# A change to a kernel

A Trainium2 kernel in raw Bass. Each change is traced through the code before it is run; then its result is given, and at the end why.

## The inputs

The reference program's inputs, by name, type and shape:

~~~text
x: float32 [1, 4096, 512]
ctx_1024: float32 [1, 3202, 512]
L0_xattn_W_q: float32 [512, 128]
L0_xattn_W_k: float32 [512, 128]
L0_xattn_W_v: float32 [512, 128]
L0_xattn_W_o: float32 [128, 512]
L0_xattn_w1: float32 [512, 512]
L0_xattn_b1: float32 [512]
L0_xattn_w2: float32 [512, 512]
L0_xattn_b2: float32 [512]
L1_xattn_Wq: float32 [512, 512]
L1_xattn_Wkv: float32 [1024, 512]
L1_xattn_Wo: float32 [512, 512]
L1_xattn_bo: float32 [512]
L1_xattn_ln_q_g: float32 [512]
L1_xattn_ln_q_b: float32 [512]
L1_xattn_ln_kv_g: float32 [512]
L1_xattn_ln_kv_b: float32 [512]
L1_xattn_W1: float32 [2048, 512]
L1_xattn_b1: float32 [2048]
L1_xattn_W2: float32 [512, 2048]
L1_xattn_b2: float32 [512]
~~~

## The kernel

This version passes the check below. Parts that the changes do not touch are left out, as marked.

~~~python
from contextlib import ExitStack, contextmanager
import concourse.bass as bass
from concourse import mybir
F32 = mybir.dt.float32
F32R = mybir.dt.float32r
ALU = mybir.AluOpType
ACT = mybir.ActivationFunctionType
AX = mybir.AxisListType
P = 128
D = 512
KT = D // P
T = 4096
NB = 512
S = 3202
ST = -(-S // P)
SPAD = ST * P
LN_EPS = 1e-5
def f32(ap):
    return ap.bitcast(F32)
@contextmanager
def phase(nc, name):
    with ExitStack() as ctx:
        sems = []
        def sb(n, shape, dt):
            return ctx.enter_context(nc.sbuf_tensor(f"{name}_{n}", shape, dt))
        def ps(n, shape):
            return ctx.enter_context(nc.psum_tensor(f"{name}_{n}", shape, F32))
        def sem(n):
            sems.append(nc.alloc_semaphore(f"{name}_{n}"))
            return sems[-1]
        yield ctx, sb, ps, sem
    nc.clear_and_free_semaphores(sems)
    nc.all_engine_barrier()
# ... lines 34 to 36 left out
    for src, hi, lo in jobs:
# ... lines 38 to 43 left out
        hi_done, lo_done = sem("w_hi_done"), sem("w_lo_done")
        block = inner.enter_context(nc.Block())
        @block.sync
        def _(sp):
            for i, (src, _, _, w) in enumerate(pieces):
                if i >= 2:
                    sp.wait_ge(lo_done, i - 1)
                sp.dma_start(stage[:, i % 2, 0:w], src).then_inc(loaded[i % 2], 16)
        @block.scalar
        def _(act):
            for i, (_, hi, _, w) in enumerate(pieces):
                act.wait_ge(loaded[i % 2], 16 * (i // 2 + 1))
                act.activation(hi, stage[:, i % 2, 0:w], ACT.Copy).then_inc(hi_done, 1)
        @block.vector
        def _(dve):
            for i, (_, hi, lo, w) in enumerate(pieces):
                dve.wait_ge(loaded[i % 2], 16 * (i // 2 + 1))
                dve.wait_ge(hi_done, i + 1)
                dve.tensor_tensor(lo, stage[:, i % 2, 0:w], f32(hi), ALU.subtract).then_inc(lo_done, 1)
def rows(w, width):
    return [w[k * P:(k + 1) * P, 0:width] for k in range(w.shape[0] // P)]
def weight(nc, ctx, name, kt, width):
    hi = ctx.enter_context(nc.sbuf_tensor(f"{name}_hi", [P, kt, width], F32R))
    lo = ctx.enter_context(nc.sbuf_tensor(f"{name}_lo", [P, kt, width], F32R))
    return hi, lo
def weight_jobs(w, dram):
    return [(src, w[0][:, k, :], w[1][:, k, :]) for k, src in enumerate(rows(dram, dram.shape[1]))]
def project(nc, name, x, tokens, weights, outs, ln=None, places=None):
    RING = 4
    full, rest = divmod(tokens, NB)
    rest_pad = -(-rest // P) * P
    BLOCKS = full + (rest > 0)
# ... lines 76 to 78 left out
        for src, wname, kind, dst in outs:
# ... lines 80 to 85 left out
    R = len(products(NB))
    uses = [len(range(s, R, RING)) for s in range(RING)]
# ... lines 88 to 101 left out
        split_weights(nc, sem, name, [j for n, w in weights.items() for j in weight_jobs(W[n], w)])
# ... lines 103 to 114 left out
        prod = [ps(f"prod{i}", [P, NB]) for i in range(RING)]
        x_loaded = [sem(f"x_loaded{i}") for i in range(2)]
        const_loaded, consts_done = sem("const_loaded"), sem("consts_done")
        dve_steps, act_steps, stats_done = sem("dve_steps"), sem("act_steps"), sem("stats_done")
        prod_done = [sem(f"prod_done{i}") for i in range(RING)]
        hi_done = [sem(f"hi_done{i}") for i in range(RING)]
        lo_done = [sem(f"lo_done{i}") for i in range(RING)]
        stored = [sem(f"stored{i}") for i in range(RING)]
# ... lines 123 to 143 left out
        block = ctx.enter_context(nc.Block())
# ... lines 145 to 186 left out
            def split(n, j):
                w = width(n)[0]
                act.wait_ge(x_loaded[j], (n + 2 - j) * 8)
                if not isinstance(n, int) or n > 1:
                    act.wait_ge(prod_done[(R - 1) % RING], (n - 1) * uses[(R - 1) % RING])
                act.activation(raw[j][0][:, :, 0:w], xt[j][:, :, 0:w], ACT.Copy).then_inc(act_steps, 1)
# ... lines 193 to 230 left out
            def split(n, j):
                w, wp = width(n)
                if wp > w:
                    dve.wait_ge(prod_done[(R - 1) % RING], (n - 1) * uses[(R - 1) % RING])
                    for t in raw[j] + (normed[j] if ln is not None else ()):
                        dve.memset(f32(t[:, :, w:wp]), 0.0)
                dve.wait_ge(act_steps, n * NACT + XH)
                step(n, XL, dve.tensor_tensor(raw[j][1][:, :, 0:w], xt[j][:, :, 0:w], f32(raw[j][0][:, :, 0:w]),
                                              ALU.subtract), False)
# ... lines 240 to 322 left out
class Layout:
    def __init__(self, hd):
        self.hd = hd
# ... lines 326 to 351 left out
        for t in range(ST):
            more = 1 + extra.get(t, 0)
# ... lines 354 to 358 left out
    def chunk(self, c):
        half, at = (1 - c % 2, c // 2) if self.HALVES == 2 else (0, c)
        keys = min(self.COLS, S - half * self.COLS)
        wide = -(-keys // (2 * (self.CHUNKS // self.HALVES))) * 2
        return half, at * wide, min(wide, keys - at * wide)
class Item:
    def __init__(self, pair, k, qb, j, half, starts=False, next_k=None, next2_k=None, first=False, last=False,
# ... lines 366 to 370 left out
        self.use = self.h * (QB // 2) + half
        self.prev_use = self.use if j == 1 else self.use - 1
        self.next_use = self.use if j == 0 else self.use + 1
        self.prev_k = 1 - k if starts else k
        self.next_k = k if next_k is None else next_k
        self.next2_k = k if next2_k is None else next2_k
# ... lines 377 to 383 stand in the diff
    SIDE, SUMS, NBATCH = L.SIDE, L.SUMS, L.NBATCH
    APART = SUMS == 1
    PAIRS = H // 2
# ... lines 387 to 389 left out
    with phase(nc, name) as (ctx, sb, ps, sem):
# ... lines 391 to 398 left out
        if APART:
            ones = sb("ones", [P, 1], F32)
            added, total = sb("added", [P, 2, NB], F32), sb("total", [P, NB], F32)
        score = [ps(f"score{i}", [P, NB]) for i in range(3)]
        mscore = [ps(f"mscore{i}", [P, NB]) for i in range(UNIT_BANKS)]
        acc = ps("acc", [P, NB])
# ... lines 405 to 409 left out
        row_loaded = [sem(f"row_loaded{i}") for i in range(2)]
        filled = sem("filled")
        score_done, exp_done, pv_done = sem("score_done"), sem("exp_done"), sem("pv_done")
# ... lines 413 to 418 stand in the diff
            def pair(p, first, last):
                for kk in range(2):
                    final = last and kk == 1
# ... lines 422 to 444 left out
        for i in range(2):
            FILLS.append((vt[i][:], 0.0))
            for half in range(HALVES):
                at = half * ROWS + ROW // 32 * 32
# ... lines 449 to 459 left out
        block = ctx.enter_context(nc.Block())
        @block.sync
        def _(sp):
            def load_kv(h, kk):
                rows = bass.ds(h * hd, hd)
                for half in range(HALVES):
                    for i, part in enumerate((0, 1, 0)):
                        at = half * ROWS + i * hd
                        sp.dma_start(f32(kt[kk][at:at + hd, :]),
                                     k[part, rows, half * L.COLS:(half + 1) * L.COLS]).then_inc(k_loaded[kk], 16)
                sp.dma_start(vt[kk][:, :, 0:hd],
                             v[bass.ds(h, 1)].rearrange("o p t d -> p (o t) d")).then_inc(v_loaded[kk], 16)
            def load_q(tile, n, loaded):
                for half in range(HALVES):
                    for i, part in enumerate((0, 0, 1)):
                        at = half * ROWS + i * hd
                        sp.dma_start(f32(tile[at:at + hd, :]),
                                     q_items[bass.ds(n, 1), part].rearrange("o r c -> (o r) c")).then_inc(loaded, 16)
            def move_row(n, j, use):
                sp.wait_ge(neg_done, n + 1)
                sp.dma_start(row[j, :].rearrange("(p t) -> p t", p=P), f32(negmax[j][:])).then_inc(row_stored[j], 16)
                sp.wait_ge(row_stored[j], use * 16 + 16)
                for half in range(HALVES):
                    at = half * ROWS + ROW
                    sp.dma_start(f32(qt[j][at:at + 1, :]), row[j:j + 1, :]).then_inc(row_loaded[j], 16)
            def store(h, qb, j, n):
                sp.wait_ge(acc_copied, n + 1)
                cols = bass.ds(qb * NB, NB)
                for i in range(SIDE):
                    sp.dma_start(acc_out[i, bass.ds(h * hd, hd), cols],
                                 acc_sb[j][i * 32:i * 32 + hd, :]).then_inc(acc_stored[j], 16)
                for i in range(SUMS):
                    at = 3 * 32 if APART else i * 32 + hd
                    sp.dma_start(sums_out[i, bass.ds(h, 1), cols],
                                 acc_sb[j][at:at + 1, :]).then_inc(acc_stored[j], 16)
            sp.wait_ge(filled, NFILL)
            load_q(qm[0], 0, qm_loaded[0])
            load_kv(0, 0)
# ... lines 498 to 503 stand in the diff
                    if not it.first:
                        sp.wait_ge(score_done, it.n * ST)
                    load_q(qt[1 - it.j], it.n + 1, q_loaded[1 - it.j])
# ... lines 507 to 514 left out
                if it.starts_head and not it.first and not it.final_head:
                    load_kv(it.h + 1, 1 - it.k)
                if not it.last:
# ... lines 518 to 525 stand in the diff
                base = it.n * ADDS
                for i in range(1, 8):
                    pool.wait_ge(exp_done, it.n * ST + 3 * i + 3)
                    if i == 1:
                        if not it.first:
                            pool.wait_ge(add_done, base)
                        pool.tensor_tensor(added[:], prob[:, 1:3], prob[:, 4:6], ALU.add).then_inc(add_done, 1)
                    else:
                        pool.wait_ge(add_done, base + i - 1)
                        pool.tensor_tensor(added[:], added[:], prob[:, 3 * i + 1:3 * i + 3],
                                           ALU.add).then_inc(add_done, 1)
                pool.wait_ge(exp_done, it.n * ST + ST)
                pool.wait_ge(add_done, base + 7)
                pool.tensor_tensor(added[:, 0], added[:, 0], prob[:, 24], ALU.add).then_inc(add_done, 1)
                pool.tensor_tensor(added[0:LAST_KEYS, 1], added[0:LAST_KEYS, 1], prob[0:LAST_KEYS, 25],
                                   ALU.add).then_inc(add_done, 1)
# ... lines 542 to 544 left out
                pool.tensor_tensor(total[:], added[:, 0], added[:, 1], ALU.add).then_inc(add_done, 1)
        @block.scalar
        def _(act):
            def copy_acc(n, j, use):
                act.wait_ge(pv_done, n * NBATCH + NBATCH)
                act.wait_ge(acc_stored[j], use * STORED)
                act.activation(acc_sb[j][0:ACC_ROWS, :], acc[0:ACC_ROWS, :], ACT.Copy).then_inc(acc_copied, 1)
# ... lines 552 to 569 left out
        def _(dve):
            def maximum(n, j, use, u):
# ... lines 572 to 576 left out
                if u == UNITS - 1:
# ... lines 578 to 580 left out
                    dve.tensor_reduce(negmax[j][:], maxes[j][:], AX.X, ALU.max, negate=True).then_inc(neg_done, 1)
# ... lines 582 to 593 left out
            for it in items(dve):
                for t in range(ST):
                    for ahead, u in units_of(it, t):
                        if ahead == 1:
# ... lines 598 to 603 stand in the diff
                t, c = divmod(u, CHUNKS)
                if not (isinstance(n, int) and n == 0 and u < UNIT_BANKS):
                    pe.wait_ge(unit_read, n * UNITS + u - UNIT_BANKS + 1)
                half, at, wide = L.chunk(c)
                r = half * ROWS
                pe.matmul(mscore[u % UNIT_BANKS][:, 0:wide], qm[j][r:r + ROW, t:NB:NB // P],
                          kt[kk][r:r + ROW, at:at + wide], start=True, stop=True).then_inc(unit_done, 1)
            def scores(it, t):
                free = score_free(it, t)
                if free is not None:
                    pe.wait_ge(exp_done, free)
                half, i = L.key_tile(t)
                r = half * ROWS
                pe.matmul(score[SCORES[it.j][t]][:], kt[it.k][r:r + C, i * P:(i + 1) * P], qt[it.j][r:r + C, :],
                          start=True, stop=True).then_inc(score_done, 1)
            def weigh(n, kk, b):
# ... lines 620 to 622 left out
                for i in L.batches[b]:
                    for c, what in L.slots[i]:
                        after = [x for later in L.slots[i + 1:] for x, _ in later if x == c]
                        if isinstance(what, tuple):
                            if what[0] == "sum":
                                pe.wait_ge(add_done, n * ADDS + ADDS)
                            mm = pe.matmul(acc[c * 32:c * 32 + 1, :], ones[:],
# ... lines 630 to 632 left out
                        half, at = L.key_tile(what)
                        mm = pe.matmul(acc[c * 32:c * 32 + 32, :], vt[kk][:, half * (ST // HALVES) + at, :],
                                       prob[:, what], start=(i == 0), stop=not after)
                mm.then_inc(pv_done, 1)
# ... lines 637 to 653 left out
            for it in items(pe):
                for s in range(GROUPS):
# ... lines 656 to 662 left out
                    if s in L.at:
                        b, last = L.at[s]
# ... lines 665 to 670 left out
                if it.last:
                    for b, last in L.at.values():
                        if last:
                            weigh(it.n, it.k, b)
def blocks_of(eng):
    B = T // NB
    with eng.Fori(0, B // 2 - 1) as i:
        yield i * 2, 0, i, True, True
        yield i * 2 + 1, 1, i, True, True
    yield B - 2, 0, B // 2 - 1, True, False
    yield B - 1, 1, B // 2 - 1, False, False
# ... lines 682 to 924 stand in the diff
    SIDE = acc.shape[0]
    QH, QD = q.shape[0], q.shape[3]
    HEADS = P // QD
    spread = [t.rearrange("h (c t) -> (h c) t", c=P // H) for t in [sums[i] for i in range(SIDE)] + [recips]]
    with phase(nc, name) as (ctx, sb, ps, sem):
        WO, W1, W2 = weight(nc, ctx, f"{name}_wo", 1, D), weight(nc, ctx, f"{name}_w1", KT, D), weight(
            nc, ctx, f"{name}_w2", HT, D)
        WQ = weight(nc, ctx, f"{name}_wq", KT, D)
        bias1, bias2, gb = sb("bias1", [P, HT], F32), sb("bias2", [P, KT], F32), sb("gb", [P, 2, KT], F32)
        biasq, eps, inv_d = sb("biasq", [P, KT], F32), sb("eps", [P, 1], F32), sb("inv_d", [P, P], F32)
        total = sb("total", [P, SIDE, H * T // P], F32)
        part = sb("part", [P, SIDE + 1, NB], F32)
        oh, ol = sb("oh", [P, NB], F32R), sb("ol", [P, NB], F32R)
        xin, X = sb("xin", [P, KT, NB], F32), sb("X", [P, KT, NB], F32)
        xh, xl = sb("xh", [P, KT, NB], F32R), sb("xl", [P, KT, NB], F32R)
        h = [sb(f"h{i}", [P, NB], F32) for i in range(2)]
        hh, hl = sb("hh", [P, HT, NB], F32R), sb("hl", [P, HT, NB], F32R)
# ... lines 942 to 947 left out
        prod = [ps(f"prod{i}", [P, NB]) for i in range(KT)]
# ... lines 949 to 952 left out
        sums_loaded, const_loaded = sem("sums_loaded"), sem("const_loaded")
        w_loaded = {n: sem(f"{n}_loaded") for n in ("wo", "w1", "w2", "wq")}
        w_hi, w_lo = sem("w_hi"), sem("w_lo")
        consts_done, total_done, recip_done, recips_stored = (
            sem("consts_done"), sem("total_done"), sem("recip_done"), sem("recips_stored"))
        gained, biasq_made, biasq_done = sem("gained"), sem("biasq_made"), sem("biasq_done")
        acc_loaded, xin_loaded = sem("acc_loaded"), sem("xin_loaded")
        sum_done, o_done, oh_done, ol_done = sem("sum_done"), sem("o_done"), sem("oh_done"), sem("ol_done")
        a_done, x_done, xh_done, xl_done = sem("a_done"), sem("x_done"), sem("xh_done"), sem("xl_done")
        hid_done, h_done, hh_done, hl_done = sem("hid_done"), sem("h_done"), sem("hh_done"), sem("hl_done")
        c_done, y_done, y_stored = sem("c_done"), sem("y_done"), sem("y_stored")
# ... lines 964 to 969 left out
        LOAD = 16 * (SIDE + H)
        W_ORDER = ["wo", "w1", "w2", "wq"]
        block = ctx.enter_context(nc.Block())
        @block.sync
        def _(sp):
            def load_acc(n):
                for i in range(SIDE):
                    sp.dma_start(part[:, i], acc[i, :, n * NB:(n + 1) * NB]).then_inc(acc_loaded, 16)
            def load_recips(n):
                for i in range(H):
                    sp.dma_start(part[i * hd:(i + 1) * hd, SIDE],
                                 recips[i:i + 1, n * NB:(n + 1) * NB].broadcast_to([hd, NB])).then_inc(acc_loaded, 16)
# ... lines 982 to 1025 left out
            def split_o(n):
                act.wait_ge(o_done, n + 1)
                act.wait_ge(a_done, n * KT)
                act.activation(oh[:], part[:, 0], ACT.Copy).then_inc(oh_done, 1)
            def split_x(n):
                act.wait_ge(hid_done, n * HT)
                for k in range(KT):
                    act.wait_ge(x_done, n * KT + k + 1)
                    act.activation(xh[:, k], X[:, k], ACT.Copy).then_inc(xh_done, 1)
            def hidden(n, m):
                act.wait_ge(hid_done, n * HT + m + 1)
                act.wait_ge(hl_done, n * HT + m - 1 if n * HT + m > 1 else 0)
                act.activation(h[m % 2][:], prod[m][:], ACT.Relu, bias=bias1[:, m:m + 1]).then_inc(h_done, 1)
                act.wait_ge(h_done, n * HT + m + 1)
                act.wait_ge(c_done, n * KT)
                act.activation(hh[:, m], h[m % 2][:], ACT.Copy).then_inc(hh_done, 1)
# ... lines 1042 to 1092 left out
            def normalise(n):
                dve.wait_ge(acc_loaded, (n + 1) * LOAD)
                for s in range(1, SIDE):
                    dve.tensor_tensor(part[:, 0], part[:, 0], part[:, s], ALU.add).then_inc(sum_done, 1)
                    dve.wait_ge(sum_done, n * (SIDE - 1) + s)
                dve.tensor_tensor(part[:, 0], part[:, 0], part[:, SIDE], ALU.mult).then_inc(o_done, 1)
            def split_o(n):
                dve.wait_ge(oh_done, n + 1)
                dve.tensor_tensor(ol[:], part[:, 0], f32(oh[:]), ALU.subtract).then_inc(ol_done, 1)
            def add_x(n):
                dve.wait_ge(xin_loaded, 16 * (n + 1))
                for d in range(KT):
                    dve.wait_ge(a_done, n * KT + d + 1)
                    dve.tensor_tensor(X[:, d], prod[d][:], xin[:, d], ALU.add).then_inc(x_done, 1)
            def split_x(n):
                dve.wait_ge(xh_done, (n + 1) * KT)
                dve.tensor_tensor(xl[:], X[:], f32(xh[:]), ALU.subtract).then_inc(xl_done, 1)
            def split_hidden(n, m):
                dve.wait_ge(hh_done, n * HT + m + 1)
                dve.tensor_tensor(hl[:, m], h[m % 2][:], f32(hh[:, m]), ALU.subtract).then_inc(hl_done, 1)
            def finish(n, d):
                if d == 0:
                    dve.wait_ge(y_stored, 16 * n)
                dve.wait_ge(c_done, n * KT + d + 1)
                dve.scalar_tensor_tensor(y[:, d], prod[d][:], bias2[:, d:d + 1], X[:, d],
                                         ALU.add, ALU.add).then_inc(y_done, 1)
# ... lines 1119 to 1201 left out
        def _(pe):
# ... lines 1203 to 1209 left out
            def attended(n):
                pe.wait_ge(ol_done, n + 1)
                if n > 0:
                    pe.wait_ge(y_done, n * KT)
                for d in range(KT):
                    products(prod[d], WO, d, (lambda k: oh[:], lambda k: ol[:]), 1).then_inc(a_done, 1)
            def hidden(n):
                pe.wait_ge(xl_done, n + 1)
                if n == 0:
                    pe.wait_ge(w_lo, 2)
                for m in range(HT):
                    if n > 1:
                        pe.wait_ge(scaled_done, (n - 2) * KT + m + 1)
                    products(prod[m], W1, m, (lambda k: xh[:, k], lambda k: xl[:, k]), KT).then_inc(hid_done, 1)
# ... lines 1224 to 1252 left out
            mm.then_inc(biasq_made, 1)
            for n in range(BLOCKS + 1):
                if n < BLOCKS:
                    if n == 0:
                        pe.wait_ge(x_done, KT)
# ... lines 1258 to 1267 left out
                if n + 1 < BLOCKS:
                    attended(n + 1)
                if n > 0:
                    queries(n - 1)
                if n < BLOCKS:
# ... lines 1273 to 1276 left out
def build(nc, a, out):
    L0, L1 = (8, 16), (16, 32)
    def scratch(n, shape):
        return nc.dram_tensor(n, shape, F32).ap()
    q, k, v, acc, sums, recips = [], [], [], [], [], []
    for i, (H, hd) in enumerate((L0, L1)):
        q.append(scratch(f"q{i}", [H, QB, 2, hd, NB]))
        k.append(scratch(f"k{i}", [2, H * hd, SPAD]))
        v.append(scratch(f"v{i}", [H, P, ST, hd]))
# ... lines 1286 to 1292 stand in the diff
            {"k0": a["L0_xattn_W_k"], "v0": a["L0_xattn_W_v"], "k1": a["L1_xattn_Wkv"][:, 0:D], "v1": a["L1_xattn_Wkv"][:, D:2 * D]},
            [("raw", "k0", "rows", k[0]), ("raw", "v0", "heads", v[0]),
             ("ln", "k1", "rows", k[1]), ("ln", "v1", "heads", v[1])],
# ... lines 1296 to 1307 stand in the diff
    import numpy as np
    import concourse.bacc as bacc
    from concourse.bass_utils import run_bass_kernel_spmd
    nc = bacc.Bacc("TRN2", target_bir_lowering=False, num_devices=1)
    arrays, aps = {}, {}
    for name, value in inputs.items():
# ... lines 1314 to 1318 left out
        if name in TRANSPOSED or value.ndim == 1:
            a = a.T
        a = np.ascontiguousarray(a)
        arrays[f"in_{name}"] = a
        aps[name] = nc.dram_tensor(f"in_{name}", a.shape, mybir.dt.from_np(a.dtype), kind="ExternalInput").ap()
    out = nc.dram_tensor("out_t", (D, T), F32, kind="ExternalOutput").ap()
# ... lines 1325 to 1327 left out
~~~

## The check

Each version is built for the chip and then run in the instruction-level simulator with its race detector on. The run must end, and the outputs must be finite and agree with the reference within bounds. A version can fail by a data race, a semaphore race, a deadlock, NaN or inf, wrong values, a read of memory that it has not written, or a refusal by the build. The simulator fills memory that was never written with NaN and refuses most reads of bytes that still belong to an earlier tile. The race detector takes semaphore waits and drains, with what follows from them, as order. Queue order serves between TensorE's matmuls and transposes, except in the row-tile case below; on another engine it does not order a compute instruction's write after an earlier compute instruction's read, whatever the distance. It also counts as data races, when nothing orders them, two engines on one PSUM bank and 32-partition quadrant, reads included; two matmuls from different row tiles of one tiling mode into one bank and quadrant; and two Pool instructions in which different Q7 cores both read or both write the same 16 partitions, the cores being counted from each operand's start partition. A wait on an engine's compute instruction covers its earlier compute instructions. Most reads of SBUF or PSUM bytes last written under another tensor's name are refused, padding included.

## Change 1, to the kernel above

~~~diff
--- before.py
+++ after.py
@@ -377,7 +377,7 @@
         self.starts_head, self.opens_next = starts, next2_k is not None and next_k is None
         self.first, self.last = first, last
 ADDS = 10
-def attention(nc, name, H, hd, q, k, v, row, acc_out, sums_out):
+def attention(nc, name, H, hd, q, k, v, row, acc_out, sums_out, weights=(), keep=()):
     SCALE = float(hd) ** -0.5
     L = Layout(hd)
     ROWS, HALVES, C, ROW = L.ROWS, L.HALVES, L.C, L.data
@@ -413,6 +413,7 @@
         unit_done, unit_read, neg_done = sem("unit_done"), sem("unit_read"), sem("neg_done")
         add_done, acc_copied = sem("add_done"), sem("acc_copied")
         acc_stored = [sem(f"acc_stored{i}") for i in range(2)]
+        w_loaded, w_hi, w_lo, w_kept = sem("w_loaded"), sem("w_hi"), sem("w_lo"), sem("w_kept")
         LOADS = 16 * 3 * HALVES
         STORED = 16 * (SIDE + SUMS)
         def items(eng):
@@ -498,6 +499,8 @@
             load_q(qm[1], 1, qm_loaded[1])
             load_q(qt[0], 0, q_loaded[0])
             load_kv(1, 1)
+            for dram, whole, _, _ in weights:
+                sp.dma_start(whole, dram).then_inc(w_loaded, 16)
             move_row(0, 0, 0)
             for it in items(sp):
                 if not it.last:
@@ -518,8 +521,12 @@
                     move_row(it.n + 1, 1 - it.j, it.next_use)
                 if it.last:
                     store(it.h, it.qb, it.j, it.n)
+            for to, half in keep:
+                sp.wait_ge(w_lo, len(weights))
+                sp.dma_start(to, f32(half)).then_inc(w_kept, 16)
             for j in range(2):
                 sp.wait_ge(acc_stored[j], H * (QB // 2) * STORED)
+            sp.wait_ge(w_kept, 16 * len(keep))
         @block.gpsimd
         def _(pool):
             for it in items(pool) if APART else ():
@@ -598,6 +605,14 @@
                             maximum(it.n + 1, 1 - it.j, it.next_use, u)
                         else:
                             maximum(it.n + 2, it.j, it.use + 1, u)
+            if weights:
+                dve.wait_ge(w_loaded, 16 * len(weights))
+            for i, (_, whole, hi, lo) in enumerate(weights):
+                dve.tensor_copy(hi, whole).then_inc(w_hi, 1)
+                dve.wait_ge(w_hi, i + 1)
+                dve.tensor_tensor(lo, whole, f32(hi), ALU.subtract).then_inc(w_lo, 1)
+            if weights:
+                dve.wait_ge(w_lo, len(weights))
         @block.tensor
         def _(pe):
             def unit(n, j, kk, u):
@@ -682,243 +697,259 @@
 TERMS = ((0, 0), (0, 1), (1, 0))
 def feature_tiles(ap, n):
     return ap.rearrange("(k p) t -> p k t", p=P)[:, :, bass.ds(n * NB, NB)]
-def output_projection(nc, name, acc, sums, recips, x, wo, bo, out):
-    KO = wo.shape[0] // P
+def ending(nc, name, acc, sums, recips, x, wo_split, bo, W1, b1, func, w2, b2, out):
+    BLOCKS = T // NB
+    F = W1[0].shape[2]
+    FT = F // P
     H = sums.shape[1]
-    hd = wo.shape[0] // H
+    hd = D // H
     HT = P // hd
-    SIDE, SUMS = acc.shape[0], sums.shape[0]
-    LOAD = 16 * (SIDE + H)
-    spread = [t.rearrange("h (c t) -> (h c) t", c=P // H) for t in [sums[i] for i in range(SUMS)] + [recips]]
+    SIDE = acc.shape[0]
+    assert sums.shape[0] == 1
+    W2_AT = [[2], [3]] + [[2 * m, 2 * m + 1] for m in range(2, FT // 2)] + [[]] * (FT // 2)
+    SUM_AT, HALF_AT, A_AT, ADD_AT = (1, 3, 5, 7), (2, 4, 6, 8), (10, 11, 12, 13), (11, 12, 13, 14)
+    spread = [t.rearrange("h (c t) -> (h c) t", c=P // H) for t in (sums[0], recips)]
     with phase(nc, name) as (ctx, sb, ps, sem):
-        WO = weight(nc, ctx, f"{name}_wo", KO, D)
-        split_weights(nc, sem, name, weight_jobs(WO, wo))
-        biaso = sb("biaso", [P, KT], F32)
-        part = [sb(f"part{i}", [P, SIDE + 1, KO, NB], F32) for i in range(2)]
-        total = sb("total", [P, SUMS, H * T // P], F32)
-        oh = [sb(f"oh{i}", [P, KO, NB], F32R) for i in range(2)]
-        ol = [sb(f"ol{i}", [P, KO, NB], F32R) for i in range(2)]
-        xin = [sb(f"xin{i}", [P, KT, NB], F32) for i in range(2)]
-        xout = [sb(f"xout{i}", [P, KT, NB], F32) for i in range(2)]
-        prod = [[ps(f"prod{i}{m}", [P, NB]) for m in range(KT)] for i in range(2)]
-        const_loaded, sums_loaded = sem("const_loaded"), sem("sums_loaded")
-        total_done, recip_done, recips_stored = sem("total_done"), sem("recip_done"), sem("recips_stored")
-        acc_loaded = [sem(f"acc_loaded{i}") for i in range(2)]
-        x_loaded = [sem(f"x_loaded{i}") for i in range(2)]
-        stored = [sem(f"stored{i}") for i in range(2)]
-        sum_done, o_done, hi_done, lo_done = sem("sum_done"), sem("o_done"), sem("hi_done"), sem("lo_done")
-        prod_done, added = sem("prod_done"), [sem(f"added{i}") for i in range(2)]
-        block = ctx.enter_context(nc.Block())
-        @block.sync
-        def _(sp):
-            if bo is not None:
-                sp.dma_start(biaso[:], bo[:, :]).then_inc(const_loaded, 16)
-            def load_acc(n, j):
-                for i in range(SIDE):
-                    sp.dma_start(part[j][:, i], feature_tiles(acc[i], n)).then_inc(acc_loaded[j], 16)
-            def load_recips(n, j):
-                for h in range(H):
-                    at = h % HT * hd
-                    sp.dma_start(part[j][at:at + hd, SIDE, h // HT, :],
-                                 recips[h:h + 1, bass.ds(n * NB, NB)].broadcast_to([hd, NB])).then_inc(acc_loaded[j], 16)
-            def load_x(n, j):
-                sp.dma_start(xin[j][:], feature_tiles(x, n)).then_inc(x_loaded[j], 16)
-            for i in range(SUMS):
-                sp.dma_start(total[:, i], spread[i]).then_inc(sums_loaded, 16)
-            for j in range(2):
-                load_acc(j, j)
-                load_x(j, j)
-            sp.wait_ge(recip_done, 1)
-            sp.dma_start(spread[SUMS], total[:, 0]).then_inc(recips_stored, 16)
-            sp.wait_ge(recips_stored, 16)
-            for j in range(2):
-                load_recips(j, j)
-            for n, j, i, more, two in blocks_of(sp):
-                if two:
-                    sp.wait_ge(lo_done, n + 1)
-                    load_acc(n + 2, j)
-                    load_recips(n + 2, j)
-                sp.wait_ge(added[j], (i + 1) * KT)
-                if two:
-                    load_x(n + 2, j)
-                sp.dma_start(feature_tiles(out, n), xout[j][:]).then_inc(stored[j], 16)
-            for j in range(2):
-                sp.wait_ge(stored[j], T // NB // 2 * 16)
-        @block.vector
-        def _(dve):
-            def normalise(n, j, i):
-                dve.wait_ge(acc_loaded[j], i * LOAD + LOAD)
-                for s in range(1, SIDE):
-                    dve.tensor_tensor(part[j][:, 0], part[j][:, 0], part[j][:, s], ALU.add).then_inc(sum_done, 1)
-                    dve.wait_ge(sum_done, n * (SIDE - 1) + s)
-                dve.tensor_tensor(part[j][:, 0], part[j][:, 0], part[j][:, SIDE], ALU.mult).then_inc(o_done, 1)
-            def split(n, j):
-                dve.wait_ge(hi_done, n + 1)
-                dve.tensor_tensor(ol[j][:], part[j][:, 0], f32(oh[j][:]), ALU.subtract).then_inc(lo_done, 1)
-            def add(n, j, i):
-                dve.wait_ge(prod_done, n + 1)
-                dve.wait_ge(x_loaded[j], i * 16 + 16)
-                dve.wait_ge(stored[j], i * 16)
-                for m in range(KT):
-                    if bo is not None:
-                        dve.scalar_tensor_tensor(xout[j][:, m], prod[j][m][:], biaso[:, m:m + 1], xin[j][:, m],
-                                                 ALU.add, ALU.add).then_inc(added[j], 1)
-                    else:
-                        dve.tensor_tensor(xout[j][:, m], prod[j][m][:], xin[j][:, m], ALU.add).then_inc(added[j], 1)
-            if bo is not None:
-                dve.wait_ge(const_loaded, 16)
-            dve.wait_ge(sums_loaded, 16 * SUMS)
-            for i in range(1, SUMS):
-                dve.tensor_tensor(total[:, 0], total[:, 0], total[:, i], ALU.add).then_inc(total_done, 1)
-                dve.wait_ge(total_done, i)
-            dve.reciprocal(total[:, 0], total[:, 0]).then_inc(recip_done, 1)
-            normalise(0, 0, 0)
-            split(0, 0)
-            for n, j, i, more, _ in blocks_of(dve):
-                if more:
-                    normalise(n + 1, 1 - j, i + j)
-                    split(n + 1, 1 - j)
-                add(n, j, i)
-        @block.scalar
-        def _(act):
-            def split(n, j):
-                act.wait_ge(o_done, n + 1)
-                act.activation(oh[j][:], part[j][:, 0], ACT.Copy).then_inc(hi_done, 1)
-            split(0, 0)
-            for n, j, _, more, _ in blocks_of(act):
-                if more:
-                    act.wait_ge(prod_done, n)
-                    split(n + 1, 1 - j)
-        @block.tensor
-        def _(pe):
-            for n, j, i, _, _ in blocks_of(pe):
-                pe.wait_ge(lo_done, n + 1)
-                pe.wait_ge(added[j], i * KT)
-                for d in range(KT):
-                    for t, (k, a, c) in enumerate([(k, a, c) for k in range(KO) for a, c in TERMS]):
-                        mm = pe.matmul(prod[j][d][:], WO[a][:, k, d * P:(d + 1) * P], (oh, ol)[c][j][:, k],
-                                       start=(t == 0), stop=(t == 3 * KO - 1))
-                mm.then_inc(prod_done, 1)
-def feed_forward(nc, name, x, w1, b1, func, w2, b2, out):
-    F = w1.shape[1]
-    FT = F // P
-    HALF = FT // 2
-    with phase(nc, name) as (ctx, sb, ps, sem):
-        W1, W2 = weight(nc, ctx, f"{name}_w1", KT, F), weight(nc, ctx, f"{name}_w2", FT, D)
-        split_weights(nc, sem, name, weight_jobs(W1, w1) + weight_jobs(W2, w2))
-        bias1, bias2 = sb("bias1", [P, FT], F32), sb("bias2", [P, KT], F32)
+        W2 = weight(nc, ctx, f"{name}_w2", FT, D)
+        WO = [sb(f"wo{i}", [P, 2, KT, P], F32R) for i in range(2)]
+        biaso, bias1, bias2 = sb("biaso", [P, KT], F32), sb("bias1", [P, FT], F32), sb("bias2", [P, KT], F32)
+        total = sb("total", [P, H * T // P], F32)
+        part = sb("part", [P, SIDE + 1, NB], F32)
         X = [sb(f"X{i}", [P, KT, NB], F32) for i in range(2)]
-        xh = [sb(f"xh{i}", [P, KT, NB], F32R) for i in range(2)]
-        xl = [sb(f"xl{i}", [P, KT, NB], F32R) for i in range(2)]
-        y = sb("y", [P, KT, NB], F32)
+        oh, ol = sb("oh", [P, KT, NB], F32R), sb("ol", [P, KT, NB], F32R)
+        xh, xl = sb("xh", [P, KT, NB], F32R), sb("xl", [P, KT, NB], F32R)
         h = [sb(f"h{i}", [P, NB], F32) for i in range(2)]
         hh = [sb(f"hh{i}", [P, NB], F32R) for i in range(2)]
         hl = [sb(f"hl{i}", [P, NB], F32R) for i in range(2)]
+        ap = [ps(f"ap{i}", [P, NB]) for i in range(2)]
         hp = [ps(f"hp{i}", [P, NB]) for i in range(2)]
-        yp = [ps(f"yp{m}", [P, NB]) for m in range(KT)]
-        const_loaded = sem("const_loaded")
-        x_loaded = [sem(f"x_loaded{i}") for i in range(2)]
-        xh_done, xl_done = sem("xh_done"), sem("xl_done")
-        hp_done = [sem(f"hp_done{i}") for i in range(2)]
-        h_done = [sem(f"h_done{i}") for i in range(2)]
-        hh_done = [sem(f"hh_done{i}") for i in range(2)]
-        hl_done = [sem(f"hl_done{i}") for i in range(2)]
-        used = [sem(f"used{i}") for i in range(2)]
-        y_done, stored = sem("y_done"), sem("stored")
+        yp = [ps(f"yp{d}", [P, NB]) for d in range(KT)]
+        sums_loaded, const_loaded, recip_done, recips_stored = (
+            sem("sums_loaded"), sem("const_loaded"), sem("recip_done"), sem("recips_stored"))
+        acc_loaded = [sem(f"acc_loaded{i}") for i in range(2)]
+        wo_loaded = [sem(f"wo_loaded{i}") for i in range(2)]
+        w2_loaded = [sem(f"w2_loaded{i}") for i in range(KT)]
+        w2_hi, w2_lo = sem("w2_hi"), sem("w2_lo")
+        x_loaded, stored = [sem(f"x_loaded{i}") for i in range(2)], [sem(f"stored{i}") for i in range(2)]
+        sum_done, o_done, oh_done, ol_done = sem("sum_done"), sem("o_done"), sem("oh_done"), sem("ol_done")
+        a_done, x_done, xh_done, xl_done = sem("a_done"), sem("x_done"), sem("xh_done"), sem("xl_done")
+        hp_done, h_done, hh_done, hl_done = sem("hp_done"), sem("h_done"), sem("hh_done"), sem("hl_done")
+        used, y_done = sem("used"), sem("y_done")
+        LOAD = 16 * (SIDE + HT)
         block = ctx.enter_context(nc.Block())
-        def hidden(n, j, more):
-            return [(n, j, m) for m in range(1, FT)] + ([(n + 1, 1 - j, 0)] if more else [])
-        def uses(n, m):
-            return m % 2, n * HALF + m // 2
-        SPLIT_AT = {m: [] for m in range(1, FT)}
-        for k in range(KT):
-            SPLIT_AT[min(FT // 2 + k * (FT // 2) // KT, FT - 1)].append(k)
+        def part_of(n, k):
+            if n == 0:
+                return (part, X[1])[k % 2], k % 2, k // 2
+            return part, 0, 2 + (n - 1) * KT + k
         @block.sync
         def _(sp):
-            sp.dma_start(bias1[:], b1[:, :]).then_inc(const_loaded, 16)
-            sp.dma_start(bias2[:], b2[:, :]).then_inc(const_loaded, 16)
+            def load_acc(n, k):
+                to, i, _ = part_of(n, k)
+                for s in range(SIDE):
+                    sp.dma_start(to[:, s], acc[s, k * P:(k + 1) * P, n * NB:(n + 1) * NB]).then_inc(acc_loaded[i], 16)
+            def load_recips(n, k):
+                to, i, _ = part_of(n, k)
+                for g in range(HT):
+                    at = k * HT + g
+                    sp.dma_start(to[g * hd:(g + 1) * hd, SIDE],
+                                 recips[at:at + 1, n * NB:(n + 1) * NB].broadcast_to([hd, NB])).then_inc(acc_loaded[i], 16)
+            def next_acc(n, k):
+                sp.wait_ge(ol_done, n * KT + k)
+                load_acc(n, k)
+                load_recips(n, k)
+            def load_wo(n, d):
+                i = n * KT + d
+                if i >= 2:
+                    sp.wait_ge(a_done, i - 1)
+                sp.dma_start(f32(WO[d % 2][:]), wo_split[d].rearrange("s p k c -> p s k c")).then_inc(wo_loaded[d % 2], 16)
+            def load_x(n):
+                sp.dma_start(X[n % 2][:], feature_tiles(x, n)).then_inc(x_loaded[n % 2], 16)
+            sp.dma_start(total[:], spread[0]).then_inc(sums_loaded, 16)
+            load_acc(0, 0)
+            load_acc(0, 1)
+            for to, dram in ((biaso[:], bo), (bias1[:], b1), (bias2[:], b2)):
+                sp.dma_start(to, dram[:, :]).then_inc(const_loaded, 16)
+            load_wo(0, 0)
+            load_wo(0, 1)
+            load_x(0)
+            sp.wait_ge(recip_done, 1)
+            sp.dma_start(spread[1], total[:]).then_inc(recips_stored, 16)
+            sp.wait_ge(recips_stored, 16)
+            load_recips(0, 0)
+            load_recips(0, 1)
+            for k in range(2, KT):
+                sp.wait_ge(ol_done, k - 1)
+                load_acc(0, k)
+                load_recips(0, k)
+            load_wo(0, 2)
+            load_wo(0, 3)
+            for m in range(FT):
+                if m < KT:
+                    sp.wait_ge(ol_done, KT)
+                else:
+                    sp.wait_ge(w2_lo, m - KT + 1)
+                sp.dma_start(X[1][:, m % KT], w2[m * P:(m + 1) * P, :]).then_inc(w2_loaded[m % KT], 16)
+                if m % KT == KT - 1:
+                    next_acc(1, m // KT)
+            sp.wait_ge(w2_lo, FT)
+            load_x(1)
+            for n in range(BLOCKS):
+                if n + 1 < BLOCKS:
+                    for k in range(KT) if n > 0 else ():
+                        next_acc(n + 1, k)
+                    for d in range(KT):
+                        load_wo(n + 1, d)
+                sp.wait_ge(y_done, (n + 1) * KT)
+                sp.dma_start(feature_tiles(out, n), X[n % 2][:]).then_inc(stored[n % 2], 16)
+                if n + 2 < BLOCKS:
+                    sp.wait_ge(stored[n % 2], 16 * (n // 2 + 1))
+                    load_x(n + 2)
             for j in range(2):
-                sp.dma_start(X[j][:], feature_tiles(x, j)).then_inc(x_loaded[j], 16)
-            for n, j, _, _, two in blocks_of(sp):
-                sp.wait_ge(y_done, (n + 1) * KT)
-                if two:
-                    sp.dma_start(X[j][:], feature_tiles(x, n + 2)).then_inc(x_loaded[j], 16)
-                sp.dma_start(feature_tiles(out, n), y[:]).then_inc(stored, 16)
-            sp.wait_ge(stored, T // NB * 16)
+                sp.wait_ge(stored[j], 16 * (BLOCKS // 2))
         @block.scalar
         def _(act):
-            def split(j, i, k):
-                if k == 0:
-                    act.wait_ge(x_loaded[j], i * 16 + 16)
-                act.activation(xh[j][:, k], X[j][:, k], ACT.Copy).then_inc(xh_done, 1)
-            def tile(n, m):
-                b, before = uses(n, m)
-                act.wait_ge(hp_done[b], before + 1)
-                act.wait_ge(hl_done[b], before)
-                act.activation(h[b][:], hp[b][:], func, bias=bias1[:, m:m + 1]).then_inc(h_done[b], 1)
-                act.wait_ge(h_done[b], before + 1)
-                act.wait_ge(used[b], before)
-                act.activation(hh[b][:], h[b][:], ACT.Copy).then_inc(hh_done[b], 1)
-            act.wait_ge(const_loaded, 32)
+            def split_o(n, k):
+                act.wait_ge(o_done, n * KT + k + 1)
+                act.wait_ge(a_done, n * KT)
+                act.activation(oh[:, k], part_of(n, k)[0][:, 0], ACT.Copy).then_inc(oh_done, 1)
+            def split_x(n, k):
+                act.wait_ge(hp_done, n * FT)
+                act.wait_ge(x_done, n * KT + KT)
+                act.activation(xh[:, k], X[n % 2][:, k], ACT.Copy).then_inc(xh_done, 1)
+            def split_w2(m):
+                act.wait_ge(w2_loaded[m % KT], 16 * (m // KT + 1))
+                act.activation(W2[0][:, m], X[1][:, m % KT], ACT.Copy).then_inc(w2_hi, 1)
+            def hidden(n, m):
+                i = n * FT + m
+                act.wait_ge(hp_done, i + 1)
+                if i >= 2:
+                    act.wait_ge(hl_done, i - 1)
+                act.activation(h[m % 2][:], hp[m % 2][:], func, bias=bias1[:, m:m + 1]).then_inc(h_done, 1)
+                act.wait_ge(h_done, i + 1)
+                if i >= 2:
+                    act.wait_ge(used, i - 1)
+                act.activation(hh[m % 2][:], h[m % 2][:], ACT.Copy).then_inc(hh_done, 1)
+            act.wait_ge(const_loaded, 16 * 3)
             for k in range(KT):
-                split(0, 0, k)
-            tile(0, 0)
-            for n, j, i, more, _ in blocks_of(act):
-                for nn, _, m in hidden(n, j, more):
-                    for k in SPLIT_AT.get(m, ()) if more else ():
-                        split(1 - j, i + j, k)
-                    tile(nn, m)
+                split_o(0, k)
+            for k in range(KT):
+                split_x(0, k)
+            for m in range(2):
+                split_w2(m)
+            for n in range(BLOCKS):
+                for m in range(FT):
+                    hidden(n, m)
+                    for i in W2_AT[m] if n == 0 else ():
+                        split_w2(i)
+                    if n + 1 < BLOCKS and m in HALF_AT:
+                        split_o(n + 1, HALF_AT.index(m))
+                for k in range(KT) if n + 1 < BLOCKS else ():
+                    split_x(n + 1, k)
         @block.vector
         def _(dve):
-            def split(n, j, k):
+            def normalise(n, k):
+                to, j, before = part_of(n, k)
+                i = n * KT + k
+                dve.wait_ge(acc_loaded[j], (before + 1) * LOAD)
+                for s in range(1, SIDE):
+                    dve.tensor_tensor(to[:, 0], to[:, 0], to[:, s], ALU.add).then_inc(sum_done, 1)
+                    dve.wait_ge(sum_done, i * (SIDE - 1) + s)
+                dve.tensor_tensor(to[:, 0], to[:, 0], to[:, SIDE], ALU.mult).then_inc(o_done, 1)
+            def split_o(n, k):
+                dve.wait_ge(oh_done, n * KT + k + 1)
+                dve.tensor_tensor(ol[:, k], part_of(n, k)[0][:, 0], f32(oh[:, k]), ALU.subtract).then_inc(ol_done, 1)
+            def add_x(n, d):
+                if d == 0:
+                    dve.wait_ge(x_loaded[n % 2], 16 * (n // 2 + 1))
+                dve.wait_ge(a_done, n * KT + d + 1)
+                dve.scalar_tensor_tensor(X[n % 2][:, d], ap[d % 2][:], biaso[:, d:d + 1], X[n % 2][:, d],
+                                         ALU.add, ALU.add).then_inc(x_done, 1)
+            def split_x(n, k):
                 dve.wait_ge(xh_done, n * KT + k + 1)
-                dve.tensor_tensor(xl[j][:, k], X[j][:, k], f32(xh[j][:, k]), ALU.subtract).then_inc(xl_done, 1)
-            def tile(n, m):
-                b, before = uses(n, m)
-                dve.wait_ge(hh_done[b], before + 1)
-                dve.tensor_tensor(hl[b][:], h[b][:], f32(hh[b][:]), ALU.subtract).then_inc(hl_done[b], 1)
-            dve.wait_ge(const_loaded, 32)
+                dve.tensor_tensor(xl[:, k], X[n % 2][:, k], f32(xh[:, k]), ALU.subtract).then_inc(xl_done, 1)
+            def split_w2(m):
+                dve.wait_ge(w2_hi, m + 1)
+                dve.tensor_tensor(W2[1][:, m], X[1][:, m % KT], f32(W2[0][:, m]), ALU.subtract).then_inc(w2_lo, 1)
+            def split_hidden(n, m):
+                dve.wait_ge(hh_done, n * FT + m + 1)
+                dve.tensor_tensor(hl[m % 2][:], h[m % 2][:], f32(hh[m % 2][:]), ALU.subtract).then_inc(hl_done, 1)
+            def finish(n):
+                dve.wait_ge(used, n * FT + FT)
+                for d in range(KT):
+                    dve.scalar_tensor_tensor(X[n % 2][:, d], yp[d][:], bias2[:, d:d + 1], X[n % 2][:, d],
+                                             ALU.add, ALU.add).then_inc(y_done, 1)
+            dve.wait_ge(const_loaded, 16 * 3)
+            dve.wait_ge(sums_loaded, 16)
+            dve.reciprocal(total[:], total[:]).then_inc(recip_done, 1)
             for k in range(KT):
-                split(0, 0, k)
-            tile(0, 0)
-            for n, j, _, more, _ in blocks_of(dve):
-                for nn, _, m in hidden(n, j, more):
-                    for k in SPLIT_AT.get(m, ()) if more else ():
-                        split(n + 1, 1 - j, k)
-                    tile(nn, m)
-                dve.wait_ge(used[(FT - 1) % 2], n * HALF + HALF)
-                dve.wait_ge(stored, n * 16)
-                for m in range(KT):
-                    dve.scalar_tensor_tensor(y[:, m], yp[m][:], bias2[:, m:m + 1], X[j][:, m],
-                                             ALU.add, ALU.add).then_inc(y_done, 1)
+                normalise(0, k)
+                split_o(0, k)
+            for d in range(KT):
+                add_x(0, d)
+            for k in range(KT):
+                split_x(0, k)
+            for m in range(2):
+                split_w2(m)
+            for n in range(BLOCKS):
+                for m in range(FT):
+                    split_hidden(n, m)
+                    for i in W2_AT[m] if n == 0 else ():
+                        split_w2(i)
+                    if n + 1 < BLOCKS:
+                        if m in SUM_AT:
+                            normalise(n + 1, SUM_AT.index(m))
+                        if m in HALF_AT:
+                            split_o(n + 1, HALF_AT.index(m))
+                        if m in ADD_AT:
+                            add_x(n + 1, ADD_AT.index(m))
+                for k in range(KT) if n + 1 < BLOCKS else ():
+                    split_x(n + 1, k)
+                finish(n)
         @block.tensor
         def _(pe):
-            def hidden_tile(n, j, m):
-                b, before = uses(n, m)
+            def attended(n, d):
+                if d == 0:
+                    pe.wait_ge(ol_done, (n + 1) * KT)
+                i = n * KT + d
+                pe.wait_ge(wo_loaded[d % 2], 16 * (i // 2 + 1))
+                if i >= 2:
+                    pe.wait_ge(x_done, i - 1)
+                for t, (k, a, c) in enumerate([(k, a, c) for k in range(KT) for a, c in TERMS]):
+                    mm = pe.matmul(ap[d % 2][:], WO[d % 2][:, a, k, :], (oh, ol)[c][:, k],
+                                   start=(t == 0), stop=(t == 3 * KT - 1))
+                mm.then_inc(a_done, 1)
+            def hidden(n, m):
+                i = n * FT + m
                 if m == 0:
                     pe.wait_ge(xl_done, (n + 1) * KT)
-                pe.wait_ge(h_done[b], before)
+                if i >= 2:
+                    pe.wait_ge(h_done, i - 1)
                 for t, (k, a, c) in enumerate([(k, a, c) for k in range(KT) for a, c in TERMS]):
-                    mm = pe.matmul(hp[b][:], W1[a][:, k, m * P:(m + 1) * P], (xh, xl)[c][j][:, k],
+                    mm = pe.matmul(hp[m % 2][:], W1[a][:, k, m * P:(m + 1) * P], (xh, xl)[c][:, k],
                                    start=(t == 0), stop=(t == 3 * KT - 1))
-                mm.then_inc(hp_done[b], 1)
+                mm.then_inc(hp_done, 1)
             def use_hidden(n, m):
-                b, before = uses(n, m)
-                pe.wait_ge(hl_done[b], before + 1)
+                i = n * FT + m
+                if n == 0:
+                    pe.wait_ge(w2_lo, m + 1)
+                pe.wait_ge(hl_done, i + 1)
                 if m == 0:
                     pe.wait_ge(y_done, n * KT)
                 for a, c in TERMS:
                     for d in range(KT):
-                        mm = pe.matmul(yp[d][:], W2[a][:, m, d * P:(d + 1) * P], (hh, hl)[c][b][:],
+                        mm = pe.matmul(yp[d][:], W2[a][:, m, d * P:(d + 1) * P], (hh, hl)[c][m % 2][:],
                                        start=(m == 0 and (a, c) == (0, 0)), stop=(m == FT - 1 and (a, c) == (1, 0)))
-                mm.then_inc(used[b], 1)
-            hidden_tile(0, 0, 0)
-            for n, j, _, more, _ in blocks_of(pe):
-                for nn, jj, m in hidden(n, j, more):
-                    hidden_tile(nn, jj, m)
-                    use_hidden(n, m - 1 if m else FT - 1)
-                if not more:
-                    use_hidden(n, FT - 1)
+                mm.then_inc(used, 1)
+            for d in range(KT):
+                attended(0, d)
+            for n in range(BLOCKS):
+                for m in range(FT):
+                    hidden(n, m)
+                    if m > 0:
+                        use_hidden(n, m - 1)
+                    if n + 1 < BLOCKS and m in A_AT:
+                        attended(n + 1, A_AT.index(m))
+                use_hidden(n, FT - 1)
 def middle(nc, name, acc, sums, recips, x, wo, w1, b1, w2, b2, gamma, beta, wq, x1, q):
     H, BLOCKS, HT = sums.shape[1], T // NB, KT
     hd = P // H
@@ -1286,7 +1317,7 @@
         acc.append(scratch(f"acc{i}", [Layout(hd).SIDE, H * hd, T]))
         sums.append(scratch(f"sums{i}", [Layout(hd).SUMS, H, T]))
         recips.append(scratch(f"recips{i}", [H, T]))
-    x1, mid = scratch("x1", [D, T]), scratch("mid", [D, T])
+    x1 = scratch("x1", [D, T])
     row = scratch("row", [2, NB])
     ctx_t, x = a["ctx_1024"], a["x"]
     project(nc, "kv", ctx_t, S,
@@ -1296,12 +1327,24 @@
             ln=(a["L1_xattn_ln_kv_g"], a["L1_xattn_ln_kv_b"]),
             places={"pe": (0.15, 0.55), "dve": (0.2, 0.4, 0.6, 0.9), "act": (0.2, 0.6, 0.9)})
     project(nc, "pq0", x, T, {"q0": a["L0_xattn_W_q"]}, [("raw", "q0", "items", q[0])])
-    attention(nc, "a0", *L0, q[0], k[0], v[0], row, acc[0], sums[0])
+    wo_split = scratch("wo_split", [KT, 2, P, KT, P])
+    with ExitStack() as ctx:
+        WO = weight(nc, ctx, "wo", KT, D)
+        whole = ctx.enter_context(nc.sbuf_tensor("wo_whole", [P, KT, D], F32))
+        attention(nc, "a0", *L0, q[0], k[0], v[0], row, acc[0], sums[0],
+                  [(a["L1_xattn_Wo"].rearrange("(k p) c -> p k c", p=P), whole[:], WO[0][:], WO[1][:])],
+                  [(wo_split[d, i], WO[i][:, :, d * P:(d + 1) * P]) for d in range(KT) for i in range(2)])
     middle(nc, "m", acc[0], sums[0], recips[0], x, a["L0_xattn_W_o"], a["L0_xattn_w1"], a["L0_xattn_b1"],
            a["L0_xattn_w2"], a["L0_xattn_b2"], a["L1_xattn_ln_q_g"], a["L1_xattn_ln_q_b"], a["L1_xattn_Wq"], x1, q[1])
-    attention(nc, "a1", *L1, q[1], k[1], v[1], row, acc[1], sums[1])
-    output_projection(nc, "o1", acc[1], sums[1], recips[1], x1, a["L1_xattn_Wo"], a["L1_xattn_bo"], mid)
-    feed_forward(nc, "f1", mid, a["L1_xattn_W1"], a["L1_xattn_b1"], ACT.Silu, a["L1_xattn_W2"], a["L1_xattn_b2"], out)
+    with ExitStack() as outer:
+        W1 = weight(nc, outer, "w1", KT, a["L1_xattn_W1"].shape[1])
+        with ExitStack() as inner:
+            whole = inner.enter_context(nc.sbuf_tensor("w1_whole", [P, KT, a["L1_xattn_W1"].shape[1]], F32))
+            attention(nc, "a1", *L1, q[1], k[1], v[1], row, acc[1], sums[1],
+                      [(src, whole[:, i, :], W1[0][:, i, :], W1[1][:, i, :])
+                       for i, src in enumerate(rows(a["L1_xattn_W1"], a["L1_xattn_W1"].shape[1]))])
+        ending(nc, "e", acc[1], sums[1], recips[1], x1, wo_split, a["L1_xattn_bo"], W1, a["L1_xattn_b1"], ACT.Silu,
+               a["L1_xattn_W2"], a["L1_xattn_b2"], out)
 TRANSPOSED = {"x", "ctx_1024", "L0_xattn_w1", "L0_xattn_w2", "L1_xattn_Wq", "L1_xattn_Wkv", "L1_xattn_Wo",
               "L1_xattn_W1", "L1_xattn_W2"}
 def kernel(**inputs):
~~~

### Trace

**Step 1. The diff, hunk by hunk.**
- `attention` gains `weights=()` and `keep=()`.
- Four semaphores are added: `w_loaded, w_hi, w_lo, w_kept`.
- SP loads each `whole` before `move_row(0, 0, 0)`.
- SP stores the `keep` pieces after its items and waits on `w_kept`.
- DVE splits `whole` into `hi` and `lo` after its items.
- `output_projection` and `feed_forward` go. `ending` replaces them: eight PSUM banks (`ap` 2, `hp` 2, `yp` 4), W2 staged through `X[1]`, WO streamed through two slots.
- `build` drops `mid`, adds DRAM `wo_split`, and wraps both attentions in stacks holding WO or W1 plus a whole copy.

**Step 2. Split inside attention.** Does `whole` land before DVE reads it? a0 has one load and waits 16. a1 has four loads and waits `16 * len(weights)` = 64, the full total, so no partial count can pass. `tensor_copy(hi, whole)` increments `w_hi`, `dve.wait_ge(w_hi, i + 1)` orders the read of `hi`, and `w_lo` is waited on at the end. All operands are in SBUF, legal for VectorE. F32 to F32R is a cast on write, as `tensor_tensor` into `lo` already does.

**Step 3. Keep.** In a0, SP waits `w_lo` >= 1, which covers the `hi` copy too. Eight DMAs send `WO[i][:, :, d*P:(d+1)*P]`, shape [128,4,128], to `wo_split[d, i]`, shape [128,4,128]. `w_kept` is waited on to 128 before WO's stack closes. In a1, `keep` is empty and the wait is for 0. DVE's split waits on nothing that SP issues after its items, so no cycle appears.

**Step 4. SBUF in a1.** W1 hi and lo take 2 x 4 x 2048 x 4 = 65536 bytes, the whole copy 32768. F = 2048 fits the schedules: `A_AT` reaches 13, `ADD_AT` 14, and `W2_AT` names tiles 2 to 15. The visible attention buffers (keys, values, 26 probability tiles, queries, accumulators) come to roughly 103 KiB with hd = 32. The total is near 199 KiB, but the allocation lines are left out, so it cannot be formed exactly.

**Step 5. SBUF in ending, in bytes.** `SIDE` is 3: the sum row sits at strip 3 and `X[1][:, SIDE]` must exist.
- W1 65536, W2 65536, WO 2 x 4096 = 8192.
- `part` 4 x 2048 = 8192, `X` 16384, `oh, ol` 16384, `xh, xl` 16384.
- `h`, `hh`, `hl` 3 x 4096 = 12288, `total` 16*4096/128*4 = 2048.
- Biases 16 + 64 + 16, or 128 with padding.

The sum is 211072. The Trainium skill's SBUF page leaves 224 - 16, about 208 KiB. It fits by about 1,700. `w1_whole` is released with `inner` before `ending`. PSUM is exactly eight banks.

**Step 6. Parts for block 0.** k=0 and 2 use `part`, k=1 and 3 use `X[1]`. `LOAD` = 16*(3+4) = 112. Load (0,2) waits `ol_done` >= 1, which follows the wait for 112 on `acc_loaded[0]`, so two fills never share a count. Its target is 224, and k=3 on semaphore 1 is likewise 224. For (1,0), `before` = 2 and the target is 336, the third fill. Could ACT still read `part[:, 0]` when it is overwritten? `ol_done` follows `oh_done`, which closes that.

The reciprocals reach DRAM before any is read: `sp.wait_ge(recips_stored, 16)`.

**Step 7. `X[1]` as W2 stage.** For m=0..3, SP waits `ol_done` >= 4, so the parts are finished. For m=4, it waits `w2_lo` >= 1; DVE has read slot 0, and ACT has too through `w2_hi`. `load_x(1)` waits `w2_lo` >= 16. Three uses, each closed before the next.

**Step 8. Does SP's interleaving deadlock?**
- After m=3, `next_acc(1,0)` needs 4 and goes.
- Loads 4 to 7 need `w2_lo` 1 to 4. Tiles 0 and 1 are split up front, 2 at m=0 and 3 at m=1.
- `next_acc(1,1)` needs `ol_done` 5, from `split_o(1,0)` at DVE m=2. Before it DVE needs tiles 4 and 5, already issued.
- DVE m=3 splits 6 and 7, both issued, then `normalise(1,1)`, whose load is released.
- Loads 8 to 11 need `w2_lo` 5 to 8, done by m=3. `next_acc(1,2)` needs 6, given at m=4 after tiles 8 and 9.
- Loads 12 to 15 need 9 to 12, done by m=5; m=6 and m=7 consume them. `next_acc(1,3)` needs 7, given at m=6, before `normalise(1,3)` at m=7.

The chain moves. ACT uses the same order of `split_w2` and `split_o`.

**Step 9. WO ring and `ap`.** For i=4, `load_wo` waits `a_done` >= 3, so use 2 of slot 0 is over; PE waits 16*3 = 48, the third load. Load (1,2) waits `a_done` 5, from `attended(1,0)` at PE m=10. `attended(1,2)` at m=12 waits `x_done` 5, from `add_x(1,0)` at DVE m=11, which needs only `a_done` 5 and `hh_done` 12. No cycle. The bank `ap[i % 2]` is rewritten only after the DVE read of i-2.

**Step 10. Hidden ring.** ACT rewrites `h[m % 2]` after `hl_done` >= i-1. That DVE read followed `hh_done`, so ACT's own earlier read is covered as well. `hh` waits `used` >= i-1, `hl` inherits it through `hh_done`, and `hp` waits `h_done` >= i-1, keeping PE and ACT in different banks.

**Step 11. Block edges.** `split_x(1)` waits `hp_done` >= 16, so PE has finished reading `xh` and `xl` of block 0. `finish(0)` waits `used` >= 16. Its in-place write of `X[0]` follows DVE's own `split_x` reads through `xl_done`, PE and `used`. `use_hidden(1, 0)` waits `y_done` >= 4 before `yp` restarts. The store waits `y_done` and the reload waits `stored`. At n=1, SP's `next_acc(2,k)` needs `ol_done` 8 to 11, given by m=6, before `load_wo(2,0)` is needed at m=10. The last block skips every n+1 action, and both `stored` semaphores reach 64.

**Step 12. Values.** `wo_split[d]` becomes [p, s, k, c], and PE reads `WO[d % 2][:, a, k, :]`, the same columns d as before. Recip row k*4+g lands at partitions 32g. `start` falls once per `yp` bank, on m=0 with (0,0). `W2_AT` has 2 + 6 + 8 = 16 entries and covers 2 to 15 once each.

**Step 13. Weighing.** No race, cycle or wrong index was found. The riskiest new access is the triple use of `X[1]`, closed by `sp.wait_ge(ol_done, KT)` and `sp.wait_ge(w2_lo, FT)`. The remaining risk is space: about 1,700 bytes spare in `ending`, and unseen allocations in a1. The forecast is a pass, with a build refusal for space as the next likeliest outcome.

Verdict before the run: it passes the check (chance of passing: 77 in 100).

### Result

The version passed the check. It also gave the right result on a Trainium2 chip.

## Why change 1 passed

A near version deadlocked:

~~~text
DeadlockException: Deadlock detected!
simulate(): machine quiescent with 52 timeline(s) still parked — deadlock:
  core 0 I-43278: parked on SemWait { wait: SyncWait { sync_type: semaphore, id: 113, ant_name: Some("e_w2_lo"), wait_mode: sem_ge_imm, wait_value: Some(5), wait_reg: None }, receive_overhead_ns: 0 }
  core 0 I-43657: parked on SemWait { wait: SyncWait { sync_type: semaphore, id: 119, ant_name: Some("e_o_done"), wait_mode: sem_ge_imm, wait_value: Some(5), wait_reg: None }, receive_overhead_ns: 4 }
[cut]
~~~

From that version to this one:

~~~diff
--- before.py
+++ after.py
@@ -707,4 +707,5 @@
     SIDE = acc.shape[0]
     assert sums.shape[0] == 1
+    W2_AT = [[2], [3]] + [[2 * m, 2 * m + 1] for m in range(2, FT // 2)] + [[]] * (FT // 2)
     SUM_AT, HALF_AT, A_AT, ADD_AT = (1, 3, 5, 7), (2, 4, 6, 8), (10, 11, 12, 13), (11, 12, 13, 14)
     spread = [t.rearrange("h (c t) -> (h c) t", c=P // H) for t in (sums[0], recips)]
@@ -753,4 +754,8 @@
                     sp.dma_start(to[g * hd:(g + 1) * hd, SIDE],
                                  recips[at:at + 1, n * NB:(n + 1) * NB].broadcast_to([hd, NB])).then_inc(acc_loaded[i], 16)
+            def next_acc(n, k):
+                sp.wait_ge(ol_done, n * KT + k)
+                load_acc(n, k)
+                load_recips(n, k)
             def load_wo(n, d):
                 i = n * KT + d
@@ -785,13 +790,12 @@
                     sp.wait_ge(w2_lo, m - KT + 1)
                 sp.dma_start(X[1][:, m % KT], w2[m * P:(m + 1) * P, :]).then_inc(w2_loaded[m % KT], 16)
+                if m % KT == KT - 1:
+                    next_acc(1, m // KT)
+            sp.wait_ge(w2_lo, FT)
+            load_x(1)
             for n in range(BLOCKS):
                 if n + 1 < BLOCKS:
-                    if n == 0:
-                        sp.wait_ge(w2_lo, FT)
-                        load_x(1)
-                    for k in range(KT):
-                        sp.wait_ge(ol_done, (n + 1) * KT + k)
-                        load_acc(n + 1, k)
-                        load_recips(n + 1, k)
+                    for k in range(KT) if n > 0 else ():
+                        next_acc(n + 1, k)
                     for d in range(KT):
                         load_wo(n + 1, d)
@@ -836,6 +840,6 @@
                 for m in range(FT):
                     hidden(n, m)
-                    if n == 0 and m + 2 < FT:
-                        split_w2(m + 2)
+                    for i in W2_AT[m] if n == 0 else ():
+                        split_w2(i)
                     if n + 1 < BLOCKS and m in HALF_AT:
                         split_o(n + 1, HALF_AT.index(m))
@@ -890,6 +894,6 @@
                 for m in range(FT):
                     split_hidden(n, m)
-                    if n == 0 and m + 2 < FT:
-                        split_w2(m + 2)
+                    for i in W2_AT[m] if n == 0 else ():
+                        split_w2(i)
                     if n + 1 < BLOCKS:
                         if m in SUM_AT:
~~~

The easiest place to break is the circle in `ending` between SP's single issue order and DVE's order in block 0. DVE takes `normalise(1, 0)` at m=1, `(1, 1)` at 3, `(1, 2)` at 5 and `(1, 3)` at 7. SP must still bring W2 tiles, each waiting for `w2_lo`.

The near version issued the block-1 parts only after `sp.wait_ge(w2_lo, FT)`. By m=1 DVE had split tiles 0 to 3, so `w2_lo` was 4, and it then waited in `normalise(1, 0)` for a part not yet issued. SP's load of tile 8 wants 5: the message's `e_w2_lo`, value 5. ACT's `split_o(1, 0)` wants `o_done` 5, the other printed wait. The message names no engines, so this pairing is likely.

Now `next_acc(1, m // KT)` follows tiles 3, 7, 11 and 15. `W2_AT` also matters. At the old pace, `m + 2`, part 3 would follow the load of tile 15, which needs `w2_lo` 12, reached at m=9, while DVE wants the part at m=7 (not run). With `W2_AT`, tile 11 is split at m=5, so the circle never closes. The rule comes from the code's waits and the message: an engine stopped in its order cannot give the later increment.

The trace in hindsight. Step 8 decided it, walking SP's loads against DVE's m=2 to 7; its counts hold. Step 9 is false where it says `add_x(1,0)` "needs only `a_done` 5 and `hh_done` 12": it also waits for `x_loaded[1]` at 16, from `load_x(1)` behind `w2_lo` 16, which DVE reaches at m=7, so no cycle follows. Step 13 ranked the reuse of `X[1]` above the interleaving, the place where the near version broke. Step 4's 103 KiB rested on left-out allocations, and F = 2048 and `SIDE` 3 were inferred. The result settles that both attentions and `ending` fit and that the order is live. The chip run, reported separately, also gave the right result.

To carry over. When one DMA queue feeds two streams, here weight tiles and next-block parts, walk its issue order against the consumer's order and check at each wait that the needed load comes before any wait on that consumer's later work. Check the consumer's pace as well as the position of the loads.
